# Two graph attention layers with gating, node softmax and residual updates

A Trainium2 kernel in raw Bass, and a series of changes to it. Each change is traced through the code, then its result is given.

The kernel works on T = 26 row tiles of 128 nodes, with one instruction stream per engine, and semaphores order every exchange between engines. The PE transposes rows and adjacency tiles and forms products from high and low float16 parts in eight PSUM banks: `tb`, `acc_a` and `acc_b`. ACT copies the high part out of a bank, the vector engine subtracts it from the same bank to get the low part, and the Pool engine casts, builds masks and does cross-partition reductions. The first layer runs `attend` per tile with a gated finish, and the second projects support and edge rows and then works on 13 pairs of tiles. Banks are reused between phases, so each refill waits on a counter that the last reader raises.

## The inputs

The reference program's inputs, by name, type and shape:

~~~text
x: float32 [3327, 256]
adj: float32 [3327, 3327]
L0_gnn_W_sa: float32 [256, 256]
L0_gnn_a_sa: float32 [1, 512]
L0_gnn_W_gcnb: float32 [256, 256]
L0_gnn_b_gcnb: float32 [256]
L0_gnn_Wa: float32 [1, 512]
L0_gnn_ba: float32 [1]
L0_gnn_Wb: float32 [1, 512]
L0_gnn_bb: float32 [1]
L1_gnn_weight: float32 [256, 256]
L1_gnn_bias: float32 [256]
L1_gnn_node_w: float32 [256, 1]
L1_gnn_edge_w: float32 [256, 256]
~~~

## The kernel

This version passes the check below. Parts that the changes do not touch are left out, as marked.

~~~python
from contextlib import ExitStack
import concourse.bass as bass
from concourse import mybir
from concourse.alu_op_type import AluOpType as ALU
ACT = mybir.ActivationFunctionType
F32, F16, BF16, U32, I32 = mybir.dt.float32, mybir.dt.float16, mybir.dt.bfloat16, mybir.dt.uint32, mybir.dt.int32
X, XY = mybir.AxisListType.X, mybir.AxisListType.XY
P = 128
BANK = 512
H_SCALE = 16.0
W_TOP = 64.0
OUT_SCALE = 1.0 / 16.0
UNSCALE = 1.0 / (H_SCALE * W_TOP * OUT_SCALE)
G_SCALE = 1024.0
MASKED = 1.0e30
LN_EXP_SCALE = 8.317766166719343
EPS_LN, EPS_ATT = 1e-5, 1e-5
RSQRT_BITS = 1597463007.0
SA, GC, ED, WT, ND, SM = 0, 256, 512, 768, 1024, 1025
WCOLS = 1032
GROUPS = [(SA, 256), (GC, 256), (ED, 256), (WT, 256), (ND, 1), (SM, 6)]
SPLITS = [(ND, 7), (GC, 256), (SA, 256), (ED, 512)]
G_SA, G_GC, G_ED, G_WT, G_ND, G_SM = range(6)
U_R, U_L = SM + 4, SM + 5
def build(nc, x, adj, W_sa, a_sa, W_gcnb, b_gcnb, Wa, ba, Wb, bb, weight, bias, node_w, edge_w, out):
    N, D = x.shape
    KC = D // P
    T = -(-N // P)
    NP = T * P
    TAIL = N - (T - 1) * P
    assert D == 256 and T % 2 == 0 and 0 < TAIL < P
    CHUNKS = [(c, min(BANK, NP - c)) for c in range(0, NP, BANK)]
    NCH = len(CHUNKS)
    CV = D + 2
    BPB = BANK // P
    GROUPS_T = [(g, min(2 * BPB, T - g)) for g in range(0, T, 2 * BPB)]
    NG = len(GROUPS_T)
    X_PARTS = [(0, 6), (6, 6), (12, 6), (18, T - 18)]
    W_LOADS = 11
    RB = 4
    LOOPED = (T - RB) // RB * RB
    SUP = 4
    assert NG == 4
    assert NCH == 7
    PAIRS = T // 2
    SB = 4
    assert PAIRS % 2 == 1 and PAIRS > 2 * SB
    with ExitStack() as ctx:
        def sb(name, shape, dt=F32):
            return ctx.enter_context(nc.sbuf_tensor(name, shape, dt))
        def sem(name):
            return ctx.enter_context(nc.semaphore(name))
# ... lines 53 to 117 left out
        def col(n):
            return cvec[:, n:n + 1]
        srmin, nmx, nmx_all, gbias, zmax, zmax_all, zsum, zsum_all, zinv, l1scale, lnb, fac, lowest = map(col, range(13))
        adj_turned = nc.dram_tensor("adj_turned", [T, P, NP], F16, kind="Internal").ap()
        sl_row = nc.dram_tensor("sl_row", [1, NP], F32, kind="Internal").ap()
        tb = [ctx.enter_context(nc.psum_tensor(f"turn{k}", [P, BANK], F32)) for k in range(4)]
        acc_a = [ctx.enter_context(nc.psum_tensor(f"acc_a{b}", [P, BANK], F32)) for b in range(2)]
        acc_b = [ctx.enter_context(nc.psum_tensor(f"acc_b{b}", [P, BANK], F32)) for b in range(2)]
        sc_bank, mx_bank, bc_bank = tb, acc_a[0], acc_a[1]
        edge_bank = [[acc_a[0], acc_a[1]], [tb[2], tb[3]]]
        y_bank, v_bank = tb, acc_a + acc_b
        tb16 = [bank[:, :].bitcast(F16) for bank in tb]
        pad_zero = sem("pad_zero")
        x_loaded = [sem(f"x_loaded{n}") for n in range(len(X_PARTS))]
        cast_ok = sem("cast_ok")
        w_pow2 = sem("w_pow2")
# ... lines 134 to 205 left out
        def split_product(pe, psum, parts_l, parts_r, start=True, stop=True):
            n = len(parts_l[0])
            for i, (a, c) in enumerate((a, c) for k in range(n) for a, c in
                                       ((parts_l[0][k], parts_r[0][k]), (parts_l[0][k], parts_r[1][k]),
                                        (parts_l[1][k], parts_r[0][k]))):
                mm = nc.tensor.matmul(psum, a, c, start=(i == 0), stop=(i == 3 * n - 1))
            return mm
        def carry(eng, mark):
            eng.sem_inc(mark, 1)
        def blocks(k):
            return range(k * BPB, min((k + 1) * BPB, T))
# ... lines 217 to 229 left out
            def load(t, b, rows=P):
                sp.dma_start(adjr[0:rows, b, 0:N], adj_rows[bass.ds(t * P, rows), :]).then_inc(adj_ready[b], 16)
            def save(t, b):
                sp.wait_ge(turn_out, NG * (t + 1))
                sp.dma_start(adj_turned[bass.ds(t, 1), :, :].squeeze(),
                             adjt[:, b, :].bitcast(F16)).then_inc(adj_saved[b], 16)
# ... lines 236 to 258 left out
            def load_raw(q, par):
                sp.dma_start(raw[par].rearrange("p (u n) -> p u n", u=2),
                             adj_turned[bass.ds(2 * q, 2), :, :].rearrange("u p n -> p u n")).then_inc(raw_loaded[par], 16)
# ... lines 262 to 275 left out
        def _(pool):
# ... lines 277 to 295 left out
            def cast(t, b, first=False):
                pool.wait_ge(adj_ready[b], 8 * (t - b) + 16)
                if not first:
                    pool.wait_ge(turn_mm, NG * t)
                carry(pool, pool_mark)
                nc.gpsimd.tensor_scalar(adj16[:, :], adjr[:, b, :], 1.0, 0.0, ALU.mult, ALU.add).then_inc(cast_ok, 1)
# ... lines 302 to 305 left out
            def low(t, b, first):
                pool.wait_ge(num_hi, t + 1)
                if not first:
                    pool.wait_ge(v_done, t - 1)
                nc.gpsimd.tensor_tensor(num[:, b, 1], chain_t[:, b], num[:, b, 0], ALU.subtract).then_inc(num_lo, 1)
            cast(1, 1)
            low(0, 0, True)
# ... lines 313 to 321 left out
            def make_mask(par):
                pool.wait_ge(raw_loaded[par], 16)
                nc.gpsimd.tensor_scalar(mask_all[par], raw[par], MASKED, -MASKED, ALU.mult, ALU.add).then_inc(mb_ok, 1)
            make_mask(0)
            pool.wait_ge(z_ok, T)
            nc.gpsimd.affine_select(out=nodes[:, T - 1:T], in_=nodes[:, T - 1:T], compare_op=ALU.is_gt,
                                    fill=-MASKED, base=TAIL, pattern=[[0, 1]], channel_multiplier=-1).then_inc(pool_sum, 1)
            pool.wait_ge(zmax_in, 1)
            nc.gpsimd.partition_all_reduce(zmax_all, zmax, P, bass.bass_isa.ReduceOp.max).then_inc(pool_sum, 1)
            pool.wait_ge(zexp_ok, 1)
            nc.gpsimd.partition_all_reduce(zsum_all, zsum, P, bass.bass_isa.ReduceOp.add).then_inc(pool_sum, 1)
            def low(t, u, par):
                pool.wait_ge(expd, t + 1)
                nc.gpsimd.tensor_tensor(num[:, u, 1], scores[par][:, :, u, :], num[:, u, 0], ALU.subtract).then_inc(p_lo, 1)
            make_mask(1)
            for u in range(2):
# ... lines 338 to 346 left out
        def _(act):
# ... lines 348 to 359 left out
            def high(layer, t, b):
                act.wait_ge(hn_turned, T * layer + t + 1)
                nc.scalar.activation(rows_t[:, 0, :, bass.ds(t * P, P)],
                                     tb[b][:, 0:D].rearrange("p (k n) -> p k n", k=KC), ACT.Relu).then_inc(rows_hi, 1)
            def small_row(k, c, w):
                act.wait_ge(small_mm, k + 1)
                nc.scalar.activation(smr[:, bass.ds(c, w)], acc_a[0][0:6, 0:w], ACT.Copy, scale=fac[0:6]).then_inc(small_out, 1)
            for t in range(BPB):
                high(0, t, t % RB)
            for t in range(BPB, 2 * BPB):
                high(0, t, t % RB)
            act.wait_ge(fac_ok, 1)
            with act.Fori(2, NCH - 1) as k:
                for n in range(BPB):
                    high(0, k * BPB + n, n % RB)
                small_row(k - 2, (k - 2) * BANK, BANK)
            for t in range((NCH - 1) * BPB, T):
                high(0, t, t % RB)
            for k in range(NCH - 3, NCH):
                small_row(k, *CHUNKS[k])
            def y_high(t, b):
                act.wait_ge(y_mm, t + 1)
                nc.scalar.activation(y_hi[:, bass.ds(t, 1), 0:D].squeeze(), y_bank[b][:, 0:D], ACT.Copy,
                                     scale=OUT_SCALE).then_inc(y_hi_ok, 1)
            with act.Fori(0, T // RB * RB - RB + 1, RB) as t0:
                for b in range(RB):
# ... lines 386 to 388 left out
            act.wait_ge(g_ok, 1)
            nc.scalar.activation(gcol[:, :], sm[:, :, 4], ACT.Exp, bias=gbias, scale=-0.01).then_inc(gcol_ok, 1)
            nc.scalar.activation(eps_col[:, :], sm[:, :, 5], ACT.Exp, bias=gbias, scale=0.01).then_inc(gcol_ok, 1)
            act.wait_ge(gcol_ok, 3)
            def v_high(t, b):
                act.wait_ge(v_mm, t + 1)
                nc.scalar.activation(v_hi[:, bass.ds(t, 1), 0:D].squeeze(), v_bank[b][:, 0:D], ACT.Copy,
                                     scale=tmp_t[:, bass.ds(t, 1)]).then_inc(v_hi_ok, 1)
            def gate_tanh(t, b):
                act.wait_ge(gate_in, t + 1)
                nc.scalar.activation(tg[:, b, :], gates[:, b, :], ACT.Tanh, scale=0.5).then_inc(gate_out, 1)
            def mix_tanh(t, b):
                act.wait_ge(mix_in, t + 1)
                nc.scalar.activation(act_out[:, b, :], mix[:, b, :], ACT.Tanh, scale=0.5).then_inc(mix_out, 1)
            def expo(t, b):
                act.wait_ge(relu_ok, t + 1)
                nc.scalar.activation(chain[:, b, :], chain[:, b, :], ACT.Exp, scale=-0.99).then_inc(exp_ok, 1)
            def turned(t, b, g, early=False):
                act.wait_ge(turn_mm, NG * t + g + 1)
                if g == 0 and not early:
                    act.wait_ge(y_done, t - 1)
                    act.wait_ge(mask_ok, t - 1)
                    act.wait_ge(adj_saved[b], 8 * (t - b))
                m, n = GROUPS_T[g]
                nc.scalar.activation(adj_t[:, b, m:m + n].rearrange("p t i -> p (t i)"), tb16[g][:, 0:n * P],
                                     ACT.Copy).then_inc(turn_out, 1)
            def numer_high(t, b, early=False):
                act.wait_ge(mask_ok, t + 1)
                if not early:
                    act.wait_ge(v_done, t - 1)
                nc.scalar.activation(num[:, b, 0], chain_t[:, b], ACT.Copy).then_inc(num_hi, 1)
            for t in range(RB):
                v_high(t, t)
            for g in range(NG):
                turned(0, 0, g, True)
            def v_highs(start, end):
                with act.Fori(start, end - RB + 1, RB) as t0:
                    for b in range(RB):
                        v_high(t0 + b, b)
            v_highs(RB, 5 * RB)
            expo(0, 0)
            v_highs(5 * RB, T // RB * RB)
            for t in range(T // RB * RB, T):
                v_high(t, t % RB)
            for g in range(NG):
                turned(1, 1, g, True)
            numer_high(0, 0, True)
            expo(1, 1)
            numer_high(1, 1, True)
            with act.Fori(2, T - 1, 2) as t0:
                for b in range(2):
# ... lines 440 to 451 left out
            for t in range(RB):
                high(1, t, t)
            gate_tanh(T - 1, 1)
            mix_tanh(T - 1, 1)
            def support_high(t, b):
                act.wait_ge(supp_mm, t + 1)
                nc.scalar.activation(nodes[:, bass.ds(t, 1)], acc_b[b][:, D:D + 1], ACT.Copy, scale=fac).then_inc(z_ok, 1)
                nc.scalar.activation(s_hi[:, bass.ds(t, 1), 0:D].squeeze(), acc_b[b][:, 0:D], ACT.Copy,
                                     scale=OUT_SCALE).then_inc(supp_hi, 1)
            act.wait_ge(fac_ok, 2)
            with act.Fori(RB, T // RB * RB - RB + 1, RB) as t0:
                for b in range(RB):
                    high(1, t0 + b, b)
                    support_high(t0 + b - SUP, (b - SUP) % 2)
            for t in range(T // RB * RB, T + SUP):
                if t < T:
                    high(1, t, t % RB)
                support_high(t - SUP, (t - SUP) % 2)
            def edge_high(k, c, w, par):
                for m in range(KC):
                    act.wait_ge(edge_mm, KC * k + m + 1)
                    nc.scalar.activation(eh_t[0][:, m, bass.ds(c, w)], edge_bank[par][m][:, 0:w], ACT.Copy,
                                         scale=OUT_SCALE).then_inc(edge_hi, 1)
            with act.Fori(0, NCH - 2, 2) as k0:
                for par in range(2):
                    edge_high(k0 + par, (k0 + par) * BANK, BANK, par)
            edge_high(NCH - 1, *CHUNKS[-1], 0)
            act.wait_ge(zneg_ok, 1)
            nc.scalar.activation(nodes[:, :], nodes[:, :], ACT.Exp, bias=zmax_all, accum_out=zsum).then_inc(zexp_ok, 1)
            def make_mask(q, par):
                act.wait_ge(raw_loaded[par], 8 * (q - par) + 16)
                nc.scalar.activation(mask_all[par], raw[par], ACT.Identity, bias=lowest, scale=MASKED).then_inc(mb_ok, 1)
            def numer(t, u, par, first=False):
                act.wait_ge(sub_ok, t + 1)
                if not first:
                    act.wait_ge(o_mm, t - 1)
                nc.scalar.activation(num[:, u, 0], scores[par][:, :, u, :], ACT.Exp, bias=lnb,
                                     scale=l1scale).then_inc(p_hi, 1)
                act.wait_ge(p_hi, t + 1)
                nc.scalar.activation(scores[par][:, :, u, :], scores[par][:, :, u, :], ACT.Exp, bias=lnb,
                                     scale=l1scale).then_inc(expd, 1)
            def store(t):
                act.wait_ge(o_ok, t + 1)
                act.dma_start(out[bass.ds(t * P, P), :], xres[:, bass.ds(t, 1), :].squeeze()).then_inc(stored, 16)
            def pair(p, par, first=False, masks_left=True):
                numer(2 * p, 0, par, first)
                if masks_left:
                    make_mask(p + 2, par)
                if not first:
                    store(2 * p - 2)
                numer(2 * p + 1, 1, par, first)
                if not first:
                    store(2 * p - 1)
# ... lines 505 to 515 left out
        def _(vec):
            count = [0]
            def step(ins):
                count[0] += 1
                ins.then_inc(dve, 1)
                vec.wait_ge(dve, count[0])
            def free(ins):
                count[0] += 1
                ins.then_inc(dve, 1)
# ... lines 525 to 529 left out
            def x_stats(n):
                t, m = X_PARTS[n]
                vec.wait_ge(x_loaded[n], 16 if n + 1 < len(X_PARTS) else 32)
                for b in range(m):
                    v.bn_stats(stats[:, t + b, :], xres[:, t + b, :]).then_inc(st_ok, 1)
# ... lines 535 to 566 left out
            def norm_stats(a, z):
                for _ in norm_steps(a, z):
                    pass
            def norm(layer, t, b, first=False):
                if not first:
                    vec.wait_ge(hn_turned, T * layer + t - RB + 1)
                v.tensor_scalar(hn[layer][:, b, :], xres[:, bass.ds(t, 1), :].squeeze(), rstd[:, bass.ds(t, 1)],
                                shift[:, bass.ds(t, 1)], ALU.mult, ALU.add).then_inc(hn_done, 1)
            def rows_low(layer, t, b):
                vec.wait_ge(rows_hi, T * layer + t + 1)
                v.scalar_tensor_tensor(out=rows_t[:, 1, :, bass.ds(t * P, P)],
                                       in0=tb[b][:, 0:D].rearrange("p (k n) -> p k n", k=KC), scalar=0.0,
                                       in1=rows_t[:, 0, :, bass.ds(t * P, P)], op0=ALU.max,
                                       op1=ALU.subtract).then_inc(rows_lo, 1)
            vec.wait_ge(st_ok, T)
            norm_stats(0, T)
# ... lines 583 to 588 left out
            step(v.tensor_scalar(wscale[:, :], wscale[:, :], W_TOP, None, ALU.mult))
            v.nop().then_inc(w_pow2, 1)
            step(v.tensor_scalar(unsc[:, :], pow2[:, :], UNSCALE, None, ALU.mult))
            step(v.tensor_tensor(l1scale, unsc[:, G_ED:G_ED + 1], unsc[:, G_ED:G_ED + 1], ALU.mult))
            step(v.tensor_scalar(fac, unsc[:, G_SM:G_SM + 1], OUT_SCALE, None, ALU.mult))
            v.nop().then_inc(fac_ok, 1)
            with vec.Fori(0, LOOPED - RB + 1, RB) as t0:
                for b in range(RB):
# ... lines 597 to 605 left out
            step(v.tensor_scalar(nmx, srmin, -1.0, None, ALU.mult))
            v.nop().then_inc(nmx_ok, 1)
            def y_low(t, b):
                vec.wait_ge(y_hi_ok, t + 1)
                v.scalar_tensor_tensor(out=y_lo[:, bass.ds(t, 1), 0:D].squeeze(), in0=y_bank[b][:, 0:D],
                                       scalar=OUT_SCALE, in1=y_hi[:, bass.ds(t, 1), 0:D].squeeze(),
                                       op0=ALU.mult, op1=ALU.subtract).then_inc(y_lo_ok, 1)
            with vec.Fori(0, T // RB * RB - RB + 1, RB) as t0:
                for b in range(RB):
                    y_low(t0 + b, b)
            for t in range(T // RB * RB, T):
                y_low(t, t % RB)
            vec.wait_ge(pool_sum, 2)
            step(v.tensor_scalar(gbias, nmx_all, -0.01, None, ALU.mult))
            v.nop().then_inc(g_ok, 1)
            step(v.tensor_copy(srt[:, :], sm[:, :, 4]))
            step(v.tensor_scalar(sm[:, :, 0:2], sm[:, :, 0:2], wscale[:, G_SM:G_SM + 1], None, ALU.mult))
            step(v.tensor_copy(y_hi[:, :, D:D + 2], sm[:, :, 0:2]))
            step(v.tensor_tensor(y_lo[:, :, D:D + 2], sm[:, :, 0:2], y_hi[:, :, D:D + 2], ALU.subtract))
            v.nop().then_inc(cols_ok, 1)
            vec.wait_ge(gcol_ok, 2)
            step(v.tensor_scalar(tmp_t[:, :], gcol[:, :], OUT_SCALE, None, ALU.mult))
            v.nop().then_inc(gcol_ok, 1)
            def sums(t, b):
                v.tensor_tensor(chain_t[:, b], slb[:, bass.ds(t * P, P)].unsqueeze(1).broadcast_to([P, T, P]),
                                srt[:, :].unsqueeze(2).broadcast_to([P, T, P]), ALU.add).then_inc(sum_ok, 1)
            def relu(t, b):
                vec.wait_ge(sum_ok, t + 1)
                v.tensor_scalar(chain[:, b, :], chain[:, b, :], 0.0, None, ALU.max).then_inc(relu_ok, 1)
            def v_low(t, b):
                vec.wait_ge(v_hi_ok, t + 1)
                v.scalar_tensor_tensor(out=v_lo[:, bass.ds(t, 1), 0:D].squeeze(), in0=v_bank[b][:, 0:D],
                                       scalar=tmp_t[:, bass.ds(t, 1)], in1=v_hi[:, bass.ds(t, 1), 0:D].squeeze(),
                                       op0=ALU.mult, op1=ALU.subtract).then_inc(v_lo_ok, 1)
            def v_lows(start, end):
                with vec.Fori(start, end - RB + 1, RB) as t0:
                    for b in range(RB):
                        v_low(t0 + b, b)
            v_lows(0, 2 * RB)
            vec.wait_ge(slb_ok, 16)
            vec.wait_ge(w_split, len(SPLITS))
            sums(0, 0)
            v_lows(2 * RB, 4 * RB)
            relu(0, 0)
            v_lows(4 * RB, T // RB * RB)
            for t in range(T // RB * RB, T):
                v_low(t, t % RB)
            FIN = 9
            def finish_a(t, b):
                vec.wait_ge(v_done, t + 1)
                v.scalar_tensor_tensor(out=gates[:, b, :], in0=acc_a[b][:, D:D + 2], scalar=unsc[:, G_SM:G_SM + 1],
                                       in1=rab[:, bass.ds(t, 1), :].squeeze(), op0=ALU.mult, op1=ALU.add).then_inc(gate_in, 1)
                v.tensor_scalar(den[:, b, 0:1], acc_b[b][:, D:D + 1], eps_col[:, bass.ds(t, 1)], None,
                                ALU.add).then_inc(fin, 1)
                v.scalar_tensor_tensor(out=mix[:, b, :], in0=acc_a[b][:, 0:D], scalar=unsc[:, G_GC:G_GC + 1],
                                       in1=bg[:, :], op0=ALU.mult, op1=ALU.add).then_inc(fin, 1)
                vec.wait_ge(fin, FIN * t + 1)
                v.reciprocal(den[:, b, 1:2], den[:, b, 0:1]).then_inc(fin, 1)
            def finish_b(t, b):
                vec.wait_ge(gate_out, t + 1)
                v.tensor_scalar(tg[:, b, :], tg[:, b, :], 0.5, 0.5, ALU.mult, ALU.add).then_inc(fin, 1)
                vec.wait_ge(fin, FIN * t + 4)
                v.tensor_scalar(den[:, b, 2:3], tg[:, b, 0:1], den[:, b, 1:2], fac, ALU.mult, ALU.mult).then_inc(fin, 1)
                v.tensor_scalar(mix[:, b, :], mix[:, b, :], tg[:, b, 1:2], None, ALU.mult).then_inc(fin, 1)
                vec.wait_ge(fin, FIN * t + 6)
                v.scalar_tensor_tensor(out=mix[:, b, :], in0=acc_b[b][:, 0:D], scalar=den[:, b, 2:3],
                                       in1=mix[:, b, :], op0=ALU.mult, op1=ALU.add).then_inc(mix_in, 1)
            def finish_c(t, b):
                vec.wait_ge(mix_out, t + 1)
                v.tensor_scalar(act_out[:, b, :], act_out[:, b, :], 0.5, 0.5, ALU.mult, ALU.add).then_inc(fin, 1)
                vec.wait_ge(fin, FIN * t + 7)
                xt = xres[:, bass.ds(t, 1), :].squeeze()
                v.tensor_tensor(xt, act_out[:, b, :], xt, ALU.add).then_inc(fin, 1)
                vec.wait_ge(fin, FIN * t + 8)
                v.bn_stats(stats[:, bass.ds(t, 1), :].squeeze(), xt).then_inc(fin, 1)
            def attend(t, b, early=False):
                if not early:
                    vec.wait_ge(num_lo, t - 1)
                if not (early and b == 0):
                    sums(t, b)
                    relu(t, b)
                if not early:
                    finish_a(t - 2, b)
                    finish_b(t - 2, b)
                    finish_c(t - 2, b)
                if early and b == 0:
                    columns()
                vec.wait_ge(exp_ok, t + 1)
                vec.wait_ge(turn_out, NG * (t + 1))
                v.tensor_tensor(chain_t[:, b], chain_t[:, b], adj_t[:, b], ALU.mult).then_inc(mask_ok, 1)
            def columns():
                step(v.tensor_scalar(gcol[:, :], gcol[:, :], G_SCALE, None, ALU.mult))
                step(v.tensor_copy(v_hi[:, :, D], gcol[:, :]))
                step(v.tensor_tensor(v_lo[:, :, D], gcol[:, :], v_hi[:, :, D], ALU.subtract))
                v.nop().then_inc(cols_ok, 1)
            attend(0, 0, True)
            vec.wait_ge(b_loaded, 16 * 4)
            for n in range(2):
                step(v.tensor_scalar(rab[:, :, n], sm[:, :, 2 + n], bab[:, n:n + 1], None, ALU.add))
            step(v.tensor_scalar(eps_col[:, :], eps_col[:, :], EPS_ATT * G_SCALE, None, ALU.mult))
            step(v.tensor_scalar(fac, unsc[:, G_SA:G_SA + 1], G_SCALE, None, ALU.mult))
            attend(1, 1, True)
            with vec.Fori(2, T - 1, 2) as t0:
                for b in range(2):
                    attend(t0 + b, b)
            vec.wait_ge(fin, FIN * (T - 2))
            norm_stats(0, T - 2)
            for t in range(RB):
                norm(1, t, t, True)
            finish_a(T - 2, 0)
            finish_b(T - 2, 0)
            finish_c(T - 2, 0)
            for t in range(RB, 2 * RB):
                norm(1, t, t % RB)
            vec.wait_ge(v_done, T)
            for t in range(RB):
                rows_low(1, t, t)
            finish_a(T - 1, 1)
            finish_b(T - 1, 1)
            finish_c(T - 1, 1)
            step(v.tensor_scalar(fac, unsc[:, G_ND:G_ND + 1], OUT_SCALE, None, ALU.mult))
            v.nop().then_inc(fac_ok, 1)
            v.memset(s_hi[:, :, D:CV], 1.0).then_inc(ones_ok, 1)
            v.memset(s_lo[:, :, D:CV], 0.0).then_inc(ones_ok, 1)
            def support_low(t, b):
                vec.wait_ge(supp_hi, t + 1)
                v.scalar_tensor_tensor(out=s_lo[:, bass.ds(t, 1), 0:D].squeeze(), in0=acc_b[b][:, 0:D],
                                       scalar=OUT_SCALE, in1=s_hi[:, bass.ds(t, 1), 0:D].squeeze(),
                                       op0=ALU.mult, op1=ALU.subtract).then_inc(supp_lo, 1)
            def rows_and_support(start, end):
                with vec.Fori(start, end - RB + 1, RB) as t0:
                    for b in range(RB):
                        rows_low(1, t0 + b, b)
                        norm(1, t0 + b + RB, b)
                        support_low(t0 + b - SUP, (b - SUP) % 2)
# ... lines 741 to 757 left out
            def edge_low(k, c, w, par):
                for m in range(KC):
                    vec.wait_ge(edge_hi, KC * k + m + 1)
                    v.scalar_tensor_tensor(out=eh_t[1][:, m, bass.ds(c, w)], in0=edge_bank[par][m][:, 0:w],
                                           scalar=OUT_SCALE, in1=eh_t[0][:, m, bass.ds(c, w)], op0=ALU.mult,
                                           op1=ALU.subtract).then_inc(edge_lo, 1)
            with vec.Fori(0, NCH - 2, 2) as k0:
                for par in range(2):
# ... lines 766 to 768 left out
            step(v.tensor_reduce(zmax, nodes[:, :], X, ALU.max))
            v.nop().then_inc(zmax_in, 1)
            vec.wait_ge(pool_sum, 4)
            step(v.tensor_scalar(zmax_all, zmax_all, -1.0, None, ALU.mult))
            v.nop().then_inc(zneg_ok, 1)
            vec.wait_ge(pool_sum, 5)
            step(v.reciprocal(zinv, zsum_all))
            step(v.tensor_scalar(nodes[:, :], nodes[:, :], zinv, unsc[:, G_WT:G_WT + 1], ALU.mult, ALU.mult))
            F1 = 3
            def scan(p, par, c, first=False):
                if c == 0:
                    vec.wait_ge(mb_ok, p + 1)
                    if not first:
                        vec.wait_ge(p_lo, 2 * p - 2)
                vec.wait_ge(sc_mm, PAIRS * p + c + 1)
                v.tensor_tensor(scores[par][:, 2 * c:2 * c + 2],
                                sc_bank[c % SB][:, :].rearrange("p (m u i) -> p m u i", u=2, i=P),
                                masks[par][:, 2 * c:2 * c + 2], ALU.add).then_inc(scan_ok, 1)
            def top(p, par):
                vec.wait_ge(mxt_mm, p + 1)
                v.tensor_reduce(negm[:, par, :], mx_bank[:, :].rearrange("p (u n) -> p u n", u=2), X, ALU.max,
                                negate=True).then_inc(negm_ok, 1)
            def off(p, par, u):
                vec.wait_ge(bc_mm, p + 1)
                v.tensor_tensor(scores[par][:, :, u, :], scores[par][:, :, u, :],
                                bc_bank[:, u * P:(u + 1) * P].unsqueeze(1).broadcast_to([P, T, P]), ALU.add).then_inc(sub_ok, 1)
            def biggest(p, par, c, first=False):
                vec.wait_ge(scan_ok, PAIRS * p + c + 1)
                if c > 1:
                    vec.wait_ge(mx_ok, (PAIRS - 1) * p + c - 1)
                elif not first:
                    vec.wait_ge(mxt_mm, p)
                chunk = [scores[par][:, 2 * n:2 * n + 2].rearrange("p m u i -> p (m u i)") for n in (0, c)]
                v.tensor_tensor(run_max, chunk[0] if c == 1 else run_max, chunk[1], ALU.max).then_inc(mx_ok, 1)
            def keep(par, u):
                v.tensor_scalar(den[:, u, 3:4], negm[:, par, u:u + 1], 0.5 * MASKED, None, ALU.is_lt).then_inc(keep_ok, 1)
# ... lines 805 to 817 left out
            def pair(p, par, first=False, last=False):
                for c in range(PAIRS):
                    if not last:
                        scan(p + 1, 1 - par, c, first)
                        if c > 1:
                            biggest(p + 1, 1 - par, c - 1)
                    if c == 0:
                        top(p, par)
                        vec.wait_ge(negm_ok, p + 1)
                    if c == 1:
                        if not first:
                            finish(2 * p - 2, 0)
                        keep(par, 0)
                        off(p, par, 0)
                    if c == 4:
                        off(p, par, 1)
                    if c == 8:
                        if not first:
                            finish(2 * p - 1, 1)
                        keep(par, 1)
                if not last:
                    biggest(p + 1, 1 - par, PAIRS - 1)
# ... lines 840 to 854 left out
        def _(pe):
            pe.wait_ge(ident_ok, 3)
            def lhs(t):
                return [[rows_t[:, q, k, bass.ds(t * P, P)] for k in range(KC)] for q in range(2)]
            def wcols(c, w):
                return [[m[:, k, c:c + w] for k in range(KC)] for m in (whi, wlo)]
            def row_turn(layer, t, b, first=False):
                pe.wait_ge(hn_done, T * layer + t + 1)
                if not first:
                    pe.wait_ge(rows_lo, T * layer + t - RB + 1)
                for k in range(KC):
                    tr = nc.tensor.transpose(tb[b][:, k * P:(k + 1) * P], hn[layer][:, b, k * P:(k + 1) * P], ident[:, :])
                tr.then_inc(hn_turned, 1)
            def small_rows(k, c, w, first=False):
                pe.wait_ge(rows_lo, k * BPB + min(BPB, w // P))
                if not first:
                    pe.wait_ge(small_out, k)
                split_product(pe, acc_a[0][0:6, 0:w], wcols(SM, 6),
                              [[rows_t[:, q, j, bass.ds(c, w)] for j in range(KC)] for q in range(2)]).then_inc(small_mm, 1)
# ... lines 874 to 887 left out
            def project(t, bank, c, done, read, first=False):
                if not first:
                    pe.wait_ge(read, t - RB + 1)
                split_product(pe, bank[:, 0:D], lhs(t), wcols(c, D)).then_inc(done, 1)
            def project_rest(banks, c, done, read):
                with pe.Fori(RB, T // RB * RB - RB + 1, RB) as t0:
                    for b in range(RB):
                        project(t0 + b, banks[b], c, done, read)
                for t in range(T // RB * RB, T):
                    project(t, banks[t % RB], c, done, read)
# ... lines 898 to 905 left out
            def turn(t, g, first=False):
                if g == 0:
                    pe.wait_ge(cast_ok, t + 1)
                if not first:
                    pe.wait_ge(turn_out, NG * (t - 1) + g + 1)
                m, n = GROUPS_T[g]
                for j in range(n):
                    tr = nc.tensor.transpose(tb16[g][:, j * P:(j + 1) * P], adj16[:, (m + j) * P:(m + j + 1) * P],
                                             ident16[:, :])
                tr.then_inc(turn_mm, 1)
            def gather(t, b, g):
                pe.wait_ge(turn_out, NG * t + g + 1)
                m0, n = GROUPS_T[g]
                for m in range(m0, m0 + n):
                    for q, y in enumerate((y_hi, y_lo)):
                        mm = nc.tensor.matmul(acc_a[b][:, 0:CV], adj_t[:, b, m], y[:, m, :],
                                              start=(m == 0 and q == 0), stop=(m == T - 1 and q == 1))
                if g == NG - 1:
                    mm.then_inc(y_done, 1)
            def attend(t, b, last=False):
                pe.wait_ge(num_hi, t + 1)
                for m in range(T):
                    for q, y in enumerate((v_hi, v_lo)):
                        nc.tensor.matmul(acc_b[b][:, 0:D + 1], num[:, b, 0, m], y[:, m, 0:D + 1],
                                         start=(m == 0 and q == 0), stop=False)
                if last:
                    for n in range(RB):
                        row_turn(1, n, n, True)
                pe.wait_ge(num_lo, t + 1)
                for m in range(T):
                    mm = nc.tensor.matmul(acc_b[b][:, 0:D + 1], num[:, b, 1, m], v_hi[:, m, 0:D + 1],
                                          start=False, stop=(m == T - 1))
                mm.then_inc(v_done, 1)
            def tile0(t, b, last=False):
                pe.wait_ge(mix_in, t - 1)
                for g in range(NG):
                    if not last:
                        turn(t + 1, g)
                    gather(t, b, g)
                attend(t, b, last)
# ... lines 946 to 952 left out
            for g in range(NG):
                turn(1, g)
            pe.wait_ge(cols_ok, 1)
            pe.wait_ge(v_lo_ok, T)
            for b in range(2):
                for g in range(NG):
                    gather(b, b, g)
            pe.wait_ge(cols_ok, 2)
            attend(0, 0)
            for g in range(NG):
# ... lines 963 to 967 left out
            tile0(T - 2, 0)
            tile0(T - 1, 1, last=True)
            def support(t, b, first=False):
                pe.wait_ge(rows_lo, T + t + 1)
                if not first:
                    pe.wait_ge(supp_lo, t - 1)
                split_product(pe, acc_b[b][:, 0:D + 1], lhs(t), wcols(WT, D + 1)).then_inc(supp_mm, 1)
            for t in range(RB, 2 * RB):
                row_turn(1, t, t % RB)
            pe.wait_ge(w_split, len(SPLITS))
            pe.wait_ge(mix_in, T)
            for t in range(RB):
                support(t, t % 2, t < 2)
            with pe.Fori(2 * RB, T // RB * RB - RB + 1, RB) as t0:
                for b in range(RB):
                    row_turn(1, t0 + b, b)
                    support(t0 + b - RB, b % 2)
# ... lines 985 to 988 left out
            def edge(k, c, w, par, first=False):
                for m in range(KC):
                    if not first:
                        pe.wait_ge(edge_lo, KC * (k - 2) + m + 1)
                    split_product(pe, edge_bank[par][m][:, 0:w], wcols(ED + m * P, P),
                                  [[rows_t[:, q, j, bass.ds(c, w)] for j in range(KC)] for q in range(2)]).then_inc(edge_mm, 1)
            edge(0, 0, BANK, 0, first=True)
            edge(1, BANK, BANK, 1, first=True)
            with pe.Fori(2, NCH - 2, 2) as k0:
                for par in range(2):
                    edge(k0 + par, (k0 + par) * BANK, BANK, par)
            edge(NCH - 1, *CHUNKS[-1], 0)
            pe.wait_ge(edge_lo, KC * NCH)
            pe.wait_ge(supp_lo, T)
            pe.wait_ge(ones_ok, 2)
            def score(p, c, first=False):
                if c >= SB or not first:
                    pe.wait_ge(scan_ok, PAIRS * p + c - SB + 1 if c >= SB else PAIRS * p - PAIRS + max(range(c, PAIRS, SB)) + 1)
                for n in range(2):
                    m = 2 * c + n
                    mm = split_product(pe, sc_bank[c % SB][:, n * 2 * P:(n + 1) * 2 * P],
                                       [[eh_t[q][:, j, m * P:(m + 1) * P] for j in range(KC)] for q in range(2)],
                                       [[eh_t[q][:, j, bass.ds(p * 2 * P, 2 * P)] for j in range(KC)] for q in range(2)])
                mm.then_inc(sc_mm, 1)
            def turn_max(p, first=False):
                pe.wait_ge(mx_ok, (PAIRS - 1) * (p + 1))
                if not first:
                    pe.wait_ge(negm_ok, p)
                for n in range(2):
                    for u in range(2):
                        tr = nc.tensor.transpose(mx_bank[:, (2 * u + n) * P:(2 * u + n + 1) * P],
                                                 run_max[:, (2 * n + u) * P:(2 * n + u + 1) * P], ident[:, :])
                tr.then_inc(mxt_mm, 1)
            def spread_max(p, par, first=False):
                pe.wait_ge(negm_ok, p + 1)
                if not first:
                    pe.wait_ge(sub_ok, 2 * p)
                for u in range(2):
                    tr = nc.tensor.transpose(bc_bank[:, u * P:(u + 1) * P],
                                             negm[:, par, u:u + 1].broadcast_to([P, P]), ident[:, :])
                tr.then_inc(bc_mm, 1)
            ROW_STEPS = [(0, s, m) for m in range(T) for s in (s_hi, s_lo)] + [(1, s_hi, m) for m in range(T)]
            def rows_out(pair_no, u, start, end, first=False, final=False):
                t = 2 * pair_no + u
                for n in range(start, end):
                    if n == 0:
                        pe.wait_ge(p_hi, t + 1)
                        if not first:
                            pe.wait_ge(fin1, F1 * (t - 1))
                    if n == 2 * T:
                        if final:
                            pe.wait_ge(p_lo_last, 1)
                        else:
                            pe.wait_ge(p_lo, t + 1)
                    a, s, m = ROW_STEPS[n]
                    mm = nc.tensor.matmul(acc_b[u][:, 0:D + 1], num[:, u, a, m], s[:, m, 0:D + 1],
                                          start=(n == 0), stop=(n == 3 * T - 1))
                if end == 3 * T:
                    mm.then_inc(o_mm, 1)
            def pair(p, par, first=False, second=False, last=False):
                for c in range(PAIRS):
                    if not last:
                        score(p + 1, c)
                    a, z = 12 * c, 12 * (c + 1)
                    if a < 3 * T and not first:
                        rows_out(p - 1, 1, a, min(z, 3 * T), second)
                    if c == 0:
                        turn_max(p, first)
                    if c == 1:
                        spread_max(p, par, first)
                    if z > 3 * T and not last:
                        rows_out(p, 0, max(a - 3 * T, 0), z - 3 * T, first)
            F1 = 3
            for c in range(PAIRS):
                score(0, c, True)
            pair(0, 0, first=True)
            pair(1, 1, second=True)
            with pe.Fori(2, PAIRS - 2, 2) as p0:
                for n in range(2):
                    pair(p0 + n, n)
            pair(PAIRS - 1, 0, last=True)
            rows_out(PAIRS - 1, 0, 0, 2 * T)
            rows_out(PAIRS - 1, 1, 0, 2 * T)
            rows_out(PAIRS - 1, 0, 2 * T, 3 * T)
            rows_out(PAIRS - 1, 1, 2 * T, 3 * T, final=True)
_INS = ['x', 'adj', 'L0_gnn_W_sa', 'L0_gnn_a_sa', 'L0_gnn_W_gcnb', 'L0_gnn_b_gcnb', 'L0_gnn_Wa', 'L0_gnn_ba',
        'L0_gnn_Wb', 'L0_gnn_bb', 'L1_gnn_weight', 'L1_gnn_bias', 'L1_gnn_node_w', 'L1_gnn_edge_w']
def kernel(**inputs):
    import numpy as _np
    import concourse.bacc as _bacc
    from concourse import mybir as _mybir
    from concourse.bass_utils import run_bass_kernel_spmd as _run
    nc = _bacc.Bacc("TRN2", target_bir_lowering=False, num_devices=1)
    arrays, args = {}, []
    for name in _INS:
        a = _np.ascontiguousarray(inputs[name])
        arrays[f"in_{name}"] = a
        args.append(nc.dram_tensor(f"in_{name}", a.shape, _mybir.dt.from_np(a.dtype), kind="ExternalInput").ap())
    out = nc.dram_tensor("out_x", inputs['x'].shape, _mybir.dt.float32, kind="ExternalOutput").ap()
    build(nc, *args, out)
    r = _run(nc, [arrays], core_ids=[0])
    return r.results[0]["out_x"]
~~~

## The check

Each version is built for the chip and then run in the instruction-level simulator with its race detector on. The run must end, and the outputs must be finite and agree with the reference within bounds. A version can fail by a data race (a PSUM bank conflict among them), a semaphore race, a deadlock, NaN or inf, wrong values, a read of memory that it has not written, or a refusal by the build. The simulator fills memory that was never written with NaN and refuses most reads of bytes that still belong to an earlier tile.

## Change 1, to the kernel above

~~~diff
--- before.py
+++ after.py
@@ -971,6 +971,7 @@
                 pe.wait_ge(rows_lo, T + t + 1)
                 if not first:
                     pe.wait_ge(supp_lo, t - 1)
+                    pe.wait_ge(z_ok, t - 1)
                 split_product(pe, acc_b[b][:, 0:D + 1], lhs(t), wcols(WT, D + 1)).then_inc(supp_mm, 1)
             for t in range(RB, 2 * RB):
                 row_turn(1, t, t % RB)
@@ -1000,6 +1001,7 @@
             edge(NCH - 1, *CHUNKS[-1], 0)
             pe.wait_ge(edge_lo, KC * NCH)
             pe.wait_ge(supp_lo, T)
+            pe.wait_ge(z_ok, T)
             pe.wait_ge(ones_ok, 2)
             def score(p, c, first=False):
                 if c >= SB or not first:
~~~

The change makes the PE wait on `z_ok` in `support` before it refills a bank of `acc_b`, and on `z_ok` at T before the scores. Two things are to be checked: whether every `z_ok` count that the PE awaits is reached by `support_high` calls that need no later PE work, and whether each `acc_b` bank's reads by ACT and the vector engine end before `support` refills it.

`support_high` raises `z_ok` once, on the `nodes` copy, and its calls cover tiles 0 to 19 in the loop and 20 to 25 behind it: 26, which is T. `support(t)` already awaited `supp_lo` at t - 1. That count comes from `support_low(t - 2)`, which waited for `supp_hi` at t - 1, and `supp_hi` is raised by the second instruction of `support_high(t - 2)`. The first instruction of that call raises `z_ok` to t - 1. The new wait therefore needs no PE work that the old one did not, and the wait at T stands behind `supp_lo` at T in the same way.

Tiles 0 and 1 fill `acc_b` behind `mix_in` at T, the last `finish_b` read. From tile 2 on, `z_ok` covers the `nodes` read and `supp_lo` covers `support_low` and, through `supp_hi`, the `s_hi` read. Between readers, the page "PSUM — Partial Sum Buffer" of the Trainium skill makes ScalarE's queue strictly first in, first out, so `supp_hi` on the later copy vouches for both ACT reads before `support_low` starts.

Verdict: it passes the check.

Result: the version passed the check.

## Change 2, to the kernel above

This one passes the check and is taken as given; some later changes start from it.

~~~diff
--- before.py
+++ after.py
@@ -370,12 +370,13 @@
                 high(0, t, t % RB)
             act.wait_ge(fac_ok, 1)
             with act.Fori(2, NCH - 1) as k:
+                small_row(k - 2, (k - 2) * BANK, BANK)
                 for n in range(BPB):
                     high(0, k * BPB + n, n % RB)
-                small_row(k - 2, (k - 2) * BANK, BANK)
+            small_row(NCH - 3, *CHUNKS[NCH - 3])
             for t in range((NCH - 1) * BPB, T):
                 high(0, t, t % RB)
-            for k in range(NCH - 3, NCH):
+            for k in range(NCH - 2, NCH):
                 small_row(k, *CHUNKS[k])
             def y_high(t, b):
                 act.wait_ge(y_mm, t + 1)
~~~

## Change 3, on top of change 2

~~~diff
--- before.py
+++ after.py
@@ -682,9 +682,10 @@
             def attend(t, b, early=False):
                 if not early:
                     vec.wait_ge(num_lo, t - 1)
-                if not (early and b == 0):
-                    sums(t, b)
-                    relu(t, b)
+                v.tensor_tensor(chain_t[:, b], slb[:, bass.ds(t * P, P)].unsqueeze(1).broadcast_to([P, T, P]),
+                                srt[:, :].unsqueeze(2).broadcast_to([P, T, P]), ALU.add).then_inc(sum_ok, 1)
+                vec.wait_ge(sum_ok, t + 1)
+                v.tensor_scalar(chain[:, b, :], chain[:, b, :], 0.0, None, ALU.max).then_inc(relu_ok, 1)
                 if not early:
                     finish_a(t - 2, b)
                     finish_b(t - 2, b)
@@ -699,6 +700,7 @@
                 step(v.tensor_copy(v_hi[:, :, D], gcol[:, :]))
                 step(v.tensor_tensor(v_lo[:, :, D], gcol[:, :], v_hi[:, :, D], ALU.subtract))
                 v.nop().then_inc(cols_ok, 1)
+            vec.wait_ge(slb_ok, 16)
             attend(0, 0, True)
             vec.wait_ge(b_loaded, 16 * 4)
             for n in range(2):
@@ -711,13 +713,9 @@
                     attend(t0 + b, b)
             vec.wait_ge(fin, FIN * (T - 2))
             norm_stats(0, T - 2)
-            for t in range(RB):
-                norm(1, t, t, True)
             finish_a(T - 2, 0)
             finish_b(T - 2, 0)
             finish_c(T - 2, 0)
-            for t in range(RB, 2 * RB):
-                norm(1, t, t % RB)
             vec.wait_ge(v_done, T)
             for t in range(RB):
                 rows_low(1, t, t)
~~~

The change inlines the sum and relu in `attend` for every tile, adds a `slb_ok` wait, and drops the `norm(1, ...)` calls for the first `2 * RB` tiles. Two things are to be checked: whether tile 0 of `chain` is written, and `sum_ok` and `relu_ok` raised, once per tile as `expo` expects, and whether `hn[1]` and `hn_done` are supplied for every `row_turn(1, ...)`.

`sums(0, 0)` and `relu(0, 0)` still run between the `v_lows` calls and leave `sum_ok` and `relu_ok` at 1. `attend(0, 0, True)` has lost its guard and writes `chain_t[:, 0]` again, an add that raises `sum_ok` to 2 when it ends. The wait behind it, `vec.wait_ge(sum_ok, t + 1)`, asks for 1, which the first sum already gave. The max therefore reads `chain` with nothing awaiting the add that writes it. The Trainium skill's page "VectorE: DVE Perf Modes" says that the flush between two vector instructions does not make such a read safe without a semaphore. This is a data race, and `relu_ok` also runs one ahead for `expo(1, 1)`.

`row_turn(1, 0, 0, True)` awaits `hn_done` at T + 1 inside the PE's `attend` of tile 25, ahead of the matmul that raises `v_done` to T. The `norm(1, ...)` calls that remain stand behind `vec.wait_ge(v_done, T)`. That circle is a second fault, a deadlock, but it lies at tile 25 and the race at tile 0 comes first.

Verdict: it fails with a data race.

Result: the version failed with a data race.

~~~text
RaceCondition: Single-core race (core 0)
READ(chain) without proper synchronization with prior op WRITE(chain) which is DVE instruction #184, but this READ is only synchronized with DVE instructions through #179.
Prior Instruction I-1708 : DVE TensorTensor wait:S[slb_ok]>=16 out=[dt.float32@chain_set:[[6656, 128], [1, 3328]]] in=[dt.float32@slb_set:[[3328, 128], [0, 26], [1, 128]], dt.float32@srt_set:[[26, 128], [1, 26], [0, 128]]] op=AluOpType.add  update:S[sum_ok]++1
[cut]
~~~

## Change 4, on top of change 2

~~~diff
--- before.py
+++ after.py
@@ -124,7 +124,8 @@
         acc_a = [ctx.enter_context(nc.psum_tensor(f"acc_a{b}", [P, BANK], F32)) for b in range(2)]
         acc_b = [ctx.enter_context(nc.psum_tensor(f"acc_b{b}", [P, BANK], F32)) for b in range(2)]
         sc_bank, mx_bank, bc_bank = tb, acc_a[0], acc_a[1]
-        edge_bank = [[acc_a[0], acc_a[1]], [tb[2], tb[3]]]
+        edge_bank = [[tb[2], tb[3]], [acc_a[0], acc_a[1]]]
+        supp_bank = [acc_a[0], acc_b[0]]
         y_bank, v_bank = tb, acc_a + acc_b
         tb16 = [bank[:, :].bitcast(F16) for bank in tb]
         pad_zero = sem("pad_zero")
@@ -426,11 +427,10 @@
                 with act.Fori(start, end - RB + 1, RB) as t0:
                     for b in range(RB):
                         v_high(t0 + b, b)
-            v_highs(RB, 5 * RB)
-            expo(0, 0)
-            v_highs(5 * RB, T // RB * RB)
+            v_highs(RB, T // RB * RB)
             for t in range(T // RB * RB, T):
                 v_high(t, t % RB)
+            expo(0, 0)
             for g in range(NG):
                 turned(1, 1, g, True)
             numer_high(0, 0, True)
@@ -456,8 +456,8 @@
             mix_tanh(T - 1, 1)
             def support_high(t, b):
                 act.wait_ge(supp_mm, t + 1)
-                nc.scalar.activation(nodes[:, bass.ds(t, 1)], acc_b[b][:, D:D + 1], ACT.Copy, scale=fac).then_inc(z_ok, 1)
-                nc.scalar.activation(s_hi[:, bass.ds(t, 1), 0:D].squeeze(), acc_b[b][:, 0:D], ACT.Copy,
+                nc.scalar.activation(nodes[:, bass.ds(t, 1)], supp_bank[b][:, D:D + 1], ACT.Copy, scale=fac).then_inc(z_ok, 1)
+                nc.scalar.activation(s_hi[:, bass.ds(t, 1), 0:D].squeeze(), supp_bank[b][:, 0:D], ACT.Copy,
                                      scale=OUT_SCALE).then_inc(supp_hi, 1)
             act.wait_ge(fac_ok, 2)
             with act.Fori(RB, T // RB * RB - RB + 1, RB) as t0:
@@ -619,17 +619,14 @@
             vec.wait_ge(pool_sum, 2)
             step(v.tensor_scalar(gbias, nmx_all, -0.01, None, ALU.mult))
             v.nop().then_inc(g_ok, 1)
-            step(v.tensor_copy(srt[:, :], sm[:, :, 4]))
-            step(v.tensor_scalar(sm[:, :, 0:2], sm[:, :, 0:2], wscale[:, G_SM:G_SM + 1], None, ALU.mult))
-            step(v.tensor_copy(y_hi[:, :, D:D + 2], sm[:, :, 0:2]))
-            step(v.tensor_tensor(y_lo[:, :, D:D + 2], sm[:, :, 0:2], y_hi[:, :, D:D + 2], ALU.subtract))
-            v.nop().then_inc(cols_ok, 1)
             vec.wait_ge(gcol_ok, 2)
             step(v.tensor_scalar(tmp_t[:, :], gcol[:, :], OUT_SCALE, None, ALU.mult))
             v.nop().then_inc(gcol_ok, 1)
-            def sums(t, b):
-                v.tensor_tensor(chain_t[:, b], slb[:, bass.ds(t * P, P)].unsqueeze(1).broadcast_to([P, T, P]),
-                                srt[:, :].unsqueeze(2).broadcast_to([P, T, P]), ALU.add).then_inc(sum_ok, 1)
+            def sums(t, b, m=0, n=T):
+                ins = v.tensor_tensor(chain_t[:, b, m:m + n], slb[:, bass.ds(t * P, P)].unsqueeze(1).broadcast_to([P, n, P]),
+                                      srt[:, m:m + n].unsqueeze(2).broadcast_to([P, n, P]), ALU.add)
+                if m + n == T:
+                    ins.then_inc(sum_ok, 1)
             def relu(t, b):
                 vec.wait_ge(sum_ok, t + 1)
                 v.tensor_scalar(chain[:, b, :], chain[:, b, :], 0.0, None, ALU.max).then_inc(relu_ok, 1)
@@ -643,12 +640,20 @@
                     for b in range(RB):
                         v_low(t0 + b, b)
             v_lows(0, 2 * RB)
+            step(v.tensor_copy(srt[:, :], sm[:, :, 4]))
+            step(v.tensor_scalar(sm[:, :, 0:2], sm[:, :, 0:2], wscale[:, G_SM:G_SM + 1], None, ALU.mult))
+            step(v.tensor_copy(y_hi[:, :, D:D + 2], sm[:, :, 0:2]))
+            step(v.tensor_tensor(y_lo[:, :, D:D + 2], sm[:, :, 0:2], y_hi[:, :, D:D + 2], ALU.subtract))
+            v.nop().then_inc(cols_ok, 1)
+            v_lows(2 * RB, 3 * RB)
             vec.wait_ge(slb_ok, 16)
             vec.wait_ge(w_split, len(SPLITS))
-            sums(0, 0)
-            v_lows(2 * RB, 4 * RB)
+            sums(0, 0, 0, T // 2)
+            v_lows(3 * RB, 4 * RB)
+            sums(0, 0, T // 2, T // 2)
+            v_lows(4 * RB, 5 * RB)
             relu(0, 0)
-            v_lows(4 * RB, T // RB * RB)
+            v_lows(5 * RB, T // RB * RB)
             for t in range(T // RB * RB, T):
                 v_low(t, t % RB)
             FIN = 9
@@ -730,7 +735,7 @@
             v.memset(s_lo[:, :, D:CV], 0.0).then_inc(ones_ok, 1)
             def support_low(t, b):
                 vec.wait_ge(supp_hi, t + 1)
-                v.scalar_tensor_tensor(out=s_lo[:, bass.ds(t, 1), 0:D].squeeze(), in0=acc_b[b][:, 0:D],
+                v.scalar_tensor_tensor(out=s_lo[:, bass.ds(t, 1), 0:D].squeeze(), in0=supp_bank[b][:, 0:D],
                                        scalar=OUT_SCALE, in1=s_hi[:, bass.ds(t, 1), 0:D].squeeze(),
                                        op0=ALU.mult, op1=ALU.subtract).then_inc(supp_lo, 1)
             def rows_and_support(start, end):
@@ -972,11 +977,11 @@
                 pe.wait_ge(rows_lo, T + t + 1)
                 if not first:
                     pe.wait_ge(supp_lo, t - 1)
-                split_product(pe, acc_b[b][:, 0:D + 1], lhs(t), wcols(WT, D + 1)).then_inc(supp_mm, 1)
+                split_product(pe, supp_bank[b][:, 0:D + 1], lhs(t), wcols(WT, D + 1)).then_inc(supp_mm, 1)
             for t in range(RB, 2 * RB):
                 row_turn(1, t, t % RB)
             pe.wait_ge(w_split, len(SPLITS))
-            pe.wait_ge(mix_in, T)
+            pe.wait_ge(mix_in, T - 1)
             for t in range(RB):
                 support(t, t % 2, t < 2)
             with pe.Fori(2 * RB, T // RB * RB - RB + 1, RB) as t0:
@@ -994,6 +999,8 @@
                     split_product(pe, edge_bank[par][m][:, 0:w], wcols(ED + m * P, P),
                                   [[rows_t[:, q, j, bass.ds(c, w)] for j in range(KC)] for q in range(2)]).then_inc(edge_mm, 1)
             edge(0, 0, BANK, 0, first=True)
+            pe.wait_ge(supp_lo, T)
+            pe.wait_ge(mix_in, T)
             edge(1, BANK, BANK, 1, first=True)
             with pe.Fori(2, NCH - 2, 2) as k0:
                 for par in range(2):
~~~

The change moves support to `acc_a[0]` and `acc_b[0]`, swaps the edge banks, lowers a `mix_in` wait, moves the `srt` block and `expo(0, 0)` later, and halves the first `sums`. Two things are to be checked: whether each support and edge bank's earlier reads end before the PE writes it, and whether both halves of `sums(0, 0)` are complete when `relu(0, 0)` reads them.

`support(0)` and `support(1)` fill `acc_a[0]` and `acc_b[0]` behind `mix_in` at T - 1 = 25. The 25th increment is on the last read in `finish_b` of tile 24, which used these two banks, and its other reads were awaited through `gate_out` and `fin`. Tile 25 uses `acc_a[1]` and `acc_b[1]`. Later fills await `supp_lo` at t - 1, behind both ACT copies. In the version it starts from, `edge(1)` took `tb[2]` and `tb[3]` with no wait after `edge(0)` began, so their guard stands ahead of `edge(0)`, which takes them now. `edge(1)` takes `acc_a` behind `supp_lo` at T and `mix_in` at T. From `edge(2)` on, `edge_lo` covers the same bank's reads two chunks back.

`sums(0, 0, 0, T // 2)` writes blocks 0 to 12 and raises nothing. The second call writes 13 to 25, and m + n = 26 raises `sum_ok` to 1, which `relu(0, 0)` awaits. The vector queue is strictly first in, first out, so that count covers both halves, and the `step` that copies `srt` was awaited before them.

Verdict: it passes the check.

Result: the version passed the check.

## Change 5, on top of change 4

~~~diff
--- before.py
+++ after.py
@@ -1006,9 +1006,6 @@
                 for par in range(2):
                     edge(k0 + par, (k0 + par) * BANK, BANK, par)
             edge(NCH - 1, *CHUNKS[-1], 0)
-            pe.wait_ge(edge_lo, KC * NCH)
-            pe.wait_ge(supp_lo, T)
-            pe.wait_ge(ones_ok, 2)
             def score(p, c, first=False):
                 if c >= SB or not first:
                     pe.wait_ge(scan_ok, PAIRS * p + c - SB + 1 if c >= SB else PAIRS * p - PAIRS + max(range(c, PAIRS, SB)) + 1)
@@ -1068,7 +1065,9 @@
                         rows_out(p, 0, max(a - 3 * T, 0), z - 3 * T, first)
             F1 = 3
             for c in range(PAIRS):
+                pe.wait_ge(edge_lo, KC if c < 2 else KC * NCH)
                 score(0, c, True)
+            pe.wait_ge(ones_ok, 2)
             pair(0, 0, first=True)
             pair(1, 1, second=True)
             with pe.Fori(2, PAIRS - 2, 2) as p0:
~~~

The change removes the `supp_lo` wait before the scores, splits the `edge_lo` wait between the `score(0, c)` calls, and moves the `ones_ok` wait to just before `pair(0, 0)`. Two things are to be checked: whether `score(0, 0)` and `score(0, 1)` read only `eh_t` columns finished at `edge_lo` of `KC`, and whether every `sc_bank` bank is free of earlier reads when `score` first writes it.

`score(0, 0)` uses m = 0 and 1, and `score(0, 1)` uses m = 2 and 3, so the stationary parts span columns 0 to 511 and the moving parts columns 0 to 255. All lie in chunk 0, which is `BANK` = 512 wide. `edge_low` raises `edge_lo` once per m, behind `edge_hi` of the same m, so `edge_lo` at `KC` = 2 means that both halves of `eh_t[0]` and `eh_t[1]` hold that chunk. From c = 2 the wait is `KC * NCH` = 14, every chunk.

`tb[0]` and `tb[1]` were last read by `high` and `rows_low` of layer 1, and no edge uses them. The PE still awaits `supp_lo` at T before `edge(1)`; that needs `support(25)`, which awaited `rows_lo` at 52, all of those reads. `tb[2]` and `tb[3]` were last filled by `edge(6)`, and `edge_lo` at 14 covers its reads before `score(0, 2)`. From c = 4 `scan_ok` at c - 3 frees each bank. `ones_ok` stands before `pair(0, 0)`, where `rows_out` first reads column `D`.

Verdict: it passes the check.

Result: the version passed the check.
